# A change to a kernel

A Trainium2 kernel in raw Bass. Each change is traced through the code before it is run; then its result is given, and at the end why.

## The inputs

From the reference program:

~~~python
kernel_name = 'mk_xattn_seq_d1_seqx_r4_8f152c'
~~~

The reference program's inputs, by name, type and shape:

~~~text
x: float32 [8, 512, 256]
ctx_1024: float32 [8, 512, 256]
L0_xattn_scorer_logits: float32 [1, 512]
L0_xattn_ln1_g: float32 [256]
L0_xattn_ln1_b: float32 [256]
L0_xattn_c_attn_w: float32 [256, 768]
L0_xattn_c_attn_b: float32 [768]
L0_xattn_attn_proj_w: float32 [256, 256]
L0_xattn_attn_proj_b: float32 [256]
L0_xattn_lnx_g: float32 [256]
L0_xattn_lnx_b: float32 [256]
L0_xattn_q_attn_w: float32 [256, 256]
L0_xattn_q_attn_b: float32 [256]
L0_xattn_x_kv_w: float32 [256, 512]
L0_xattn_x_kv_b: float32 [512]
L0_xattn_x_proj_w: float32 [256, 256]
L0_xattn_x_proj_b: float32 [256]
L0_xattn_ln2_g: float32 [256]
L0_xattn_ln2_b: float32 [256]
L0_xattn_fc_w: float32 [256, 1024]
L0_xattn_fc_b: float32 [1024]
L0_xattn_mlp_proj_w: float32 [1024, 256]
L0_xattn_mlp_proj_b: float32 [256]
~~~

## The kernel

This version passes the check below. Parts that the changes do not touch are left out, as marked.

~~~python
from contextlib import ExitStack
import numpy as np
import concourse.bass as bass
from concourse import mybir
F32 = mybir.dt.float32
BF16 = mybir.dt.bfloat16
F32R = mybir.dt.float32r
ACT = mybir.ActivationFunctionType
ALU = mybir.AluOpType
AX = mybir.AxisListType
P = 128
NB, T, H = 8, 512, 256
NH = 16
HD = H // NH
INNER = 4 * H
EPS = 1e-5
SCALE = HD ** -0.5
TB = T // P
HC = H // P
FC = INNER // P
GH = 4
NG = NH // GH
HP = NH // HC
VW = HD + 1
VROW = NH * VW + (32 - VW)
STACK = 6 * HD
LAST = {"self": 0, "cross": 2}
KMAX = STACK + 3
KALL = KMAX + 2
STEP = 5
STEPS = -(-(P - 1) // STEP)
# ... lines 32 to 36 left out
PAIRS = FC // 2
GELU_CUBIC = 0.044715
TP = 2
COLS = {}
for _name, _n in (("ln1_g", HC), ("ln1_b", HC), ("lnx_g", HC), ("lnx_b", HC), ("ln2_g", HC),
                  ("ln2_b", HC), ("q1", HC), ("k1", HC), ("q2", HC), ("k2", HC), ("fc_b", FC)):
    COLS[_name] = (sum(n for _, n in COLS.values()), _n)
NCOL = sum(n for _, n in COLS.values())
# ... lines 45 to 48 left out
LEAD = GT + 6
PV_AT, ON_AT, MT_AFTER = {3: (0, 1), 5: (2, 3)}, 10, 2
RING = 3
# ... lines 52 to 64 stand in the diff
            45:dq1.0> 46:dk1.0>""",
    ("X", 0): """0:dR 2:v1.0 3:v1.1 5:tc.0 6:tc.1 7:dq1.1 7:dk1.1 18:k2.0 20:k2.1 22:R1 31:dk2.0""",
# ... lines 67 to 86 stand in the diff
          "tc": 0, "k2": 0, "ta1": 0, "dR": 0, "R1": 0, "p1": 0, "tx": 0, "q2": 0,
          "v2": -1, "R2": -1, "R3": -2, "dq2": 0, "dk2": 0,
          "ta2": -2, "p2": -2, "t2": -2, "f": -2, "u": -2, "G": -2, "y": -2, "ma": -2, "m": -2}
FIRST, END = -1, NB + 2
def planned(slot, like, i):
    beats = [[] for _ in range(BEATS)]
    for word in UNUSUAL.get((slot, like), PLAN[slot]).split():
        beat, _, names = word.partition(":")
        for name in names.split(","):
# ... lines 96 to 103 stand in the diff
def other(name):
    return name[0] + ("2" if name[1] == "1" else "1")
class Attn:
    def __init__(self, kind, like, i):
        off = 0 if kind == "self" else -1
        self.kind, self.like, self.b = kind, like + off, i + off
# ... lines 110 to 121 left out
def items(like, i):
    for slot in "XY":
        around = [attention_of(*at) for at in (beside(slot, like, i, -1), (slot, like, i), beside(slot, like, i, 1))]
        def fixed(name, position, part=None):
# ... lines 126 to 129 left out
        for beat in range(BEATS):
            for what in BEAT if (slot, like) not in EMPTY else ("plan",):
# ... lines 132 to 140 left out
                elif what == "plan":
                    for name, part, blike, b in plan[beat]:
                        yield name, part, blike, b, None, None
# ... lines 144 to 150 stand in the diff
    BEFORE[_like] = sum(n for key, n in _count.items() if "." not in key and is_dense(key))
    for _item in items(_like, _like) if _like < END else ():
        for _key in (_item[0], f"{_item[0]}.{_item[1]}"):
# ... lines 154 to 156 left out
        self.like, self.within = like, {}
# ... lines 158 to 162 left out
def ordered(like, i):
    seen = Seen(like)
# ... lines 165 to 171 left out
def block_kernel(nc, x, ctx, logits, w_qkv, w_proj1, w_q2, w_kv2, w_proj2, w_fc, w_mlp, cols, rows, out):
    with ExitStack() as stack:
        def sb(name, shape, dt=F32):
            return stack.enter_context(nc.sbuf_tensor(name, shape, dt))
        def sem(name):
            return stack.enter_context(nc.semaphore(name))
        max_scores = stack.enter_context(nc.psum_tensor("max_scores", [P, MAX_BANKS, T], F32))
        scores = stack.enter_context(nc.psum_tensor("scores", [P, EXP_BANKS, T], F32))
        pv_out = stack.enter_context(nc.psum_tensor("pv_out", [P, T], F32))
        dense = stack.enter_context(nc.psum_tensor("dense", [P, 2, T], F32))
        qkv_hi, qkv_lo = sb("qkv_hi", [P, HC, 3 * H], F32R), sb("qkv_lo", [P, HC, 3 * H], F32R)
# ... lines 183 to 187 left out
        mlp_w = sb("mlp_w", [P, FC, H])
        col = sb("col", [P, NCOL])
# ... lines 190 to 193 left out
        minus_half = sb("minus_half", [P, TB])
        x_in = sb("x_in", [P, TB, H])
        hidden1 = sb("hidden1", [P, TB, H])
        hold = sb("hold", [P, TB, H])
        hidden2 = sb("hidden2", [P, TB, H])
        normed = sb("normed", [P, TB, H])
# ... lines 200 to 220 stand in the diff
        row_max = sb("row_max", [P, 2, GH * TB])
        max_parts = sb("max_parts", [P, P], BF16)
        max_rows = sb("max_rows", [2 * GH * TB, P], BF16)
        WMAX = sum(widths("cross"))
        probs = sb("probs", [P, 2 * RING, WMAX])
# ... lines 226 to 231 stand in the diff
        mean_var = sb("mean_var", [P, TB, 2])
        var_eps = sb("var_eps", [P, TB])
        rstd = sb("rstd", [P, TB])
        mean_rstd = sb("mean_rstd", [P, TB])
# ... lines 236 to 241 stand in the diff
        ident_made = sem("ident_made")
        late_loaded = sem("late_loaded")
        bias_folded = sem("bias_folded")
        bias_added = sem("bias_added")
        qkv_hi_made = sem("qkv_hi_made")
        qkv_lo_made = sem("qkv_lo_made")
# ... lines 248 to 254 left out
        stack_loaded = {n: [sem(f"{n}_stacked_{half}") for half in range(2)] for n in ("q1", "k1", "q2", "k2")}
        max_loaded = sem("max_loaded")
        dense_made = sem("dense_made")
# ... lines 258 to 269 left out
        turned = {n: sem(f"{n}_turned") for n in ("t1", "tc", "tx", "t2", "ta1", "ta2")}
        low_turned = {n: sem(f"{n}_low_turned") for n in ("t1", "tc")}
        hi = {n: sem(f"{n}_hi") for n in stack_loaded}
        remains = {n: sem(f"{n}_rest") for n in stack_loaded}
        mid = {n: sem(f"{n}_mid") for n in stack_loaded}
        lo = {n: sem(f"{n}_lo") for n in stack_loaded}
        v_ready = {n: sem(f"{n}_ready") for n in ("v1", "v2")}
        sum_ready = {n: sem(f"{n}_sum") for n in ("p1", "p2")}
        inner_ready = sem("inner_ready")
        square_ready = sem("square_ready")
# ... lines 280 to 285 stand in the diff
        aggr_ready = {n: sem(f"aggr_{n}") for n in ("t1", "tx", "t2")}
        norm_step = {n: sem(f"norm_step_{n}") for n in ("t1", "tx", "t2")}
        norm_ready = {n: sem(f"norm_{n}") for n in ("t1", "tx", "t2")}
        gates_passed = sem("gates_passed")
        block = stack.enter_context(nc.Block())
        def wait(eng, sem_, value):
            if not (isinstance(value, int) and value <= 0):
                eng.wait_ge(sem_, value)
# ... lines 294 to 301 left out
        def released(item):
# ... lines 303 to 313 left out
            if name in v_ready:
                return v_ready[name], b * 2 + part + 1
            if name in sum_ready:
# ... lines 317 to 322 stand in the diff
        def prob_cols(kind):
            at, found = 0, []
            for k in range(TB):
                w = widths(kind)[TB - 1 - k]
                found.append((at, T - w, w))
                at += w
            return found
# ... lines 330 to 336 stand in the diff
            def load(loaded, *weights):
                for dst, src in weights:
                    sp.dma_start(dst, src.rearrange("(c p) n -> p c n", p=P)).then_inc(loaded, 16)
# ... lines 340 to 349 left out
            def rows_for_cross(n, half):
                keys, loaded = k_stack[n % 2][half], cross_rows_loaded[half]
                if n == 2:
                    sp.wait_ge(consts_dve, DVE_CONSTS)
                    for r in range(3):
                        sp.dma_start(keys[STACK + r:STACK + r + 1, :, :],
                                     key_parts[0:1, r:r + 1, :].to_broadcast([1, NH // 2, T])).then_inc(loaded, 16)
# ... lines 357 to 362 left out
            def body(like, i):
                for (name, part, blike, b, at, g), seen in ordered(like, i):
# ... lines 365 to 379 left out
                    if name in ("dq1", "dk1", "dq2", "dk2"):
# ... lines 381 to 383 left out
                        dst = (q_stack if name[0] == "q" else k_stack)[n % 2][part]
# ... lines 385 to 389 left out
                        src = parts[name[0]]
                        for p_, ready in ((0, hi), (1, mid), (2, lo)):
# ... lines 392 to 397 left out
                            for r, which in enumerate(PARTS[name[0]]):
                                if which == p_:
                                    sp.dma_start(dst[r * HD:(r + 1) * HD, :, :],
                                                 src[part * P // 2:(part + 1) * P // 2, p_].rearrange("p c t -> p (c t)")).then_inc(stack_loaded[name][part], 16)
                        if n == 1 and name == "k1" and part == 1:
                            constant_rows(1)
                    if name == "MT":
                        sp.wait_ge(max_rows_ready, at.n * NG + g + 1)
# ... lines 406 to 409 left out
                        if at.n == 1 and g == 2:
                            load(late_loaded, (proj2_w[:], w_proj2), (mlp_w[:], w_mlp))
                    if name == "m":
                        sp.wait_ge(out_ready, b * TB + part + 1)
                        sp.dma_start(out[b, part * P:(part + 1) * P, :], hidden2[:, part, :]).then_inc(out_stored, 16)
            iterations(sp, body)
            sp.wait_ge(out_stored, NB * TB * 16)
# ... lines 417 to 434 stand in the diff
                        pe.wait_ge(ready, before + t + 1)
                    last = pe.transpose(dst[:, t * P:(t + 1) * P], src[:, t, part * P:(part + 1) * P], ident[:])
                return last
            def by_feature(dst, w, at, src):
                for c in range(HC):
                    last = pe.matmul(dst, w[:, c, at:at + P], src[:, c, :], start=(c == 0), stop=(c == HC - 1))
                return last
            def split_by_feature(dst, w_hi, w_lo, at, src_hi, src_lo, low_ready, count):
                some = slice(at, at + P)
# ... lines 444 to 448 left out
                for c in range(HC):
                    last = pe.matmul(dst, w_hi[:, c, some], src_lo[:, c, :], start=False, stop=(c == HC - 1))
                return last
            def split_by_token(dst, src_hi, src_lo, w_hi, w_lo, at, t, low_ready, count):
                some, to = slice(t * P, (t + 1) * P), slice(at, at + H)
                for c in range(HC):
                    pe.matmul(dst, src_hi[:, c, some], w_hi[:, c, to], start=(c == 0), stop=False)
                    pe.matmul(dst, src_hi[:, c, some], w_lo[:, c, to], start=False, stop=False)
                pe.wait_ge(low_ready, count)
# ... lines 458 to 465 stand in the diff
            def body(like, i):
                k = 0
                recent = [x_ for x_ in items(like - 1, i - 1) if is_dense(x_[0])] if like > FIRST else []
                def claim():
                    if len(recent) >= 2:
                        wait(pe, *released(recent[-2]))
                    return (BEFORE[like] + k) % 2
                for item in items(like, i):
                    name, part, blike, b, at, g = item
                    if name == "M":
                        head, r = part // TILES, part % TILES
                        if part in (0, BEATS // 2):
                            n = "1" if at.kind == "self" else "2"
                            for of in ("q" + n, "k" + n):
                                pe.wait_ge(stack_loaded[of][part // (BEATS // 2)], (at.b + 1) * LOADS[of[0]] * 16)
# ... lines 481 to 489 left out
                        W = widths(at.kind)
                        bank = part % MAX_BANKS
                        wait(pe, max_scores_read, at.n * BEATS + part + 1 - MAX_BANKS)
                        c0 = 0
                        for q in MAX_TILES[r]:
# ... lines 495 to 499 left out
                            last = pe.matmul(max_scores[:, bank, c0 + m0:c0 + W[q]],
# ... lines 501 to 504 left out
                    elif name == "S":
# ... lines 506 to 512 left out
                        for kb in EXP_TILES[r]:
                            _, q0, w = prob_cols(at.kind)[kb]
                            last = pe.matmul(scores[:, part % EXP_BANKS, c0:c0 + w],
# ... lines 516 to 518 left out
                        last.then_inc(scores_made, 1)
                    elif name == "PV":
                        pe.wait_ge(masked, at.n * NH * 2 + (g + 1) * GH * 2 - (TB - 1 - part))
                        if part == 0:
                            if g == 0:
                                pe.wait_ge(v_ready["v1" if at.kind == "self" else "v2"], (at.b + 1) * 2)
                        c0, q0, w = prob_cols(at.kind)[part]
                        for j in range(GH):
                            head = g * GH + j
                            last = pe.matmul(pv_out[32 * j:32 * j + 32, q0:T],
                                             v_ones[at.n % 2][:, part, head * VW:head * VW + 32],
                                             probs[:, probs_slot(at, head), c0:c0 + w],
# ... lines 531 to 543 stand in the diff
                    if name == "MT":
                        pe.wait_ge(max_split, at.n * NG + g + 1)
                        last = pe.transpose(d.bitcast(BF16)[:, 0:P], max_parts[:], ident_b[:])
                    elif name == "ON":
                        pe.wait_ge(o_copied, at.n * NG + g + 1)
                        for t in range(TB):
                            last = pe.transpose(d[:, t * P:(t + 1) * P], o_turn[:, t * P:(t + 1) * P], ident[:])
                    elif name in ("t1", "tx", "t2"):
                        last = turn(d, x_in if name == "t1" else normed, part, norm_ready[name], b * TB)
                    elif name == "tc":
                        pe.wait_ge(ctx_loaded, (b + 1) * 16)
                        last = turn(d, x_in, part)
                    elif name in ("ta1", "ta2"):
# ... lines 557 to 559 left out
                        last = turn(d, attn_out, part)
                    elif name in ("q1", "k1"):
# ... lines 562 to 565 left out
                        last = split_by_feature(d, qkv_hi, qkv_lo, (name == "k1") * H + part * P, feat_a_hi, feat_a_lo,
                                                low_turned["t1"], (b + 1) * HC)
                    elif name == "q2":
                        pe.wait_ge(turned["tx"], (b + 1) * HC)
                        last = by_feature(d, q2_w, part * P, feat_b)
                    elif name == "k2":
# ... lines 572 to 574 left out
                        last = split_by_feature(d, kv2_hi, kv2_lo, part * P, feat_a_hi, feat_a_lo,
                                                low_turned["tc"], (b + 1) * HC)
                    elif name in ("v1", "v2"):
                        of = "t1" if name == "v1" else "tc"
                        pe.wait_ge(turned[of], (b + 1) * HC)
# ... lines 580 to 582 left out
                        for t in range(2):
                            last = split_by_token(d[:, t * H:(t + 1) * H], feat_a_hi, feat_a_lo, w_hi, w_lo, c0, 2 * part + t,
                                                  low_turned[of], (b + 1) * HC)
                    elif name in ("p1", "p2"):
                        if name == "p2" and part == 0 and blike == 0:
                            pe.wait_ge(late_loaded, 3 * 16)
                        pe.wait_ge(turned["ta1" if name == "p1" else "ta2"], (b + 1) * HC)
                        for t in range(2):
                            last = by_token(d[:, t * H:(t + 1) * H], feat_b,
                                            proj1_w if name == "p1" else proj2_w, 0, 2 * part + t)
# ... lines 593 to 602 stand in the diff
        @block.scalar
# ... lines 604 to 610 stand in the diff
            act.wait_ge(qkv_loaded, 16)
            for c in range(HC):
                nc.scalar.activation(qkv_hi[:, c, :], qkv_raw[:, c, :], ACT.Identity, scale=column("ln1_g", c)
                                     ).then_inc(qkv_hi_made, 1)
            def body(like, i):
                made = BEFORE[like]
                for (name, part, blike, b, at, g), seen in ordered(like, i):
                    if is_dense(name):
                        made = made + 1
                        d = dense[:, (BEFORE[like] + is_first[0]) % 2, :]
                        is_first[0] += 1
                    if name == "S":
                        head, r = part // TILES, part % TILES
# ... lines 624 to 629 stand in the diff
                            wait(act, pv_done, at.n * NG + g)
                        cols_ = prob_cols(at.kind)
                        c0, w = cols_[EXP_TILES[r][0]][0], sum(cols_[kb][2] for kb in EXP_TILES[r])
# ... lines 633 to 635 left out
                    elif name == "PV" and part == TB - 1:
                        act.wait_ge(pv_done, at.n * NG + g + 1)
                        nc.scalar.copy(o_turn[:], pv_out[:]).then_inc(o_copied, 1)
                    elif name in ("tx", "t2"):
                        ln = {"tx": "lnx", "t2": "ln2"}[name]
                        act.wait_ge(dense_made, made)
# ... lines 642 to 644 left out
                    elif name in low_turned:
                        act.wait_ge(dense_made, made)
                        nc.scalar.copy(feat_a_hi[:, part, :], d).then_inc(turned[name], 1)
                    elif name in ("ta1", "ta2"):
                        act.wait_ge(dense_made, made)
                        nc.scalar.copy(feat_b[:, part, :], d).then_inc(turned[name], 1)
                    elif name in hi:
                        if part == 0:
                            for n in "12":
                                for half in range(2):
                                    wait(act, stack_loaded[name[0] + n][half], seen(f"d{name[0]}{n}.{half}") * LOADS[name[0]] * 16)
                        if name in ("q1", "k1") and blike == 0 and part == 0:
                            act.wait_ge(bias_added, 1)
                        act.wait_ge(dense_made, made)
                        nc.scalar.activation(parts[name[0]][:, 0, part, :], d, ACT.Identity,
# ... lines 660 to 673 stand in the diff
                        act.wait_ge(cubic_ready, b * FC + 2 * part + 2)
                        nc.scalar.activation(gelu_temp[part], gelu_temp[part], ACT.Tanh,
                                             scale=GELU_CUBIC * (2 / np.pi) ** 0.5).then_inc(tanh_ready, 1)
# ... lines 677 to 682 left out
        def _(dve):
            for turn_ in range(2):
                nc.vector.memset(v_ones[turn_][:], 1.0)
            nc.vector.memset(max_parts[:], 0.0)
# ... lines 687 to 693 stand in the diff
                    lambda: nc.vector.tensor_tensor(key_rest[:, 0, :], key_bias[:], key_parts[:, 0, :], ALU.subtract),
                    lambda: nc.vector.tensor_copy(key_parts[:, 1, :], key_rest[:, 0, :]),
                    lambda: nc.vector.tensor_tensor(key_rest[:, 1, :], key_rest[:, 0, :], key_parts[:, 1, :], ALU.subtract),
                    lambda: nc.vector.tensor_copy(key_parts[:, 2, :], key_rest[:, 1, :]),
                )
                for n, step in enumerate(steps):
# ... lines 700 to 705 stand in the diff
                dve.wait_ge(kv2_split, 1)
                nc.vector.tensor_tensor(kv2_lo[:], kv2_raw, kv2_hi[:].bitcast(F32), ALU.subtract).then_inc(kv2_split, 1)
            def prepare():
                split_key_bias()
                split_kv2()
            def column(name, part):
                at = COLS[name][0] + part
# ... lines 713 to 728 stand in the diff
                wait(dve, norm_step["t2"], seen("p2.1") * 4)
                for t in range(TB):
                    last = nc.vector.bn_stats(stats[:, t, :], src[:, t, :])
                last.then_inc(stats_ready[name], 1)
                gate(dve, stats_ready[name], b + 1)
                for t in range(TB):
                    last = nc.vector.bn_aggr(mean_var[:, t, :], stats[:, t, :])
                last.then_inc(aggr_ready[name], 1)
            def body(like, i):
                made, k = BEFORE[like], 0
                for (name, part, blike, b, at, g), seen in ordered(like, i):
                    if is_dense(name):
                        made = made + 1
                        d = dense[:, (BEFORE[like] + k) % 2, :]
                        k += 1
# ... lines 744 to 749 stand in the diff
                        dve.wait_ge(max_scores_made, at.n * BEATS + part + 1)
                        c0 = 0
                        for q in MAX_TILES[r]:
                            c = j * TB + q
                            last = nc.vector.tensor_reduce(row_max[:, g % 2, c:c + 1],
# ... lines 755 to 757 left out
                        last.then_inc(max_scores_read, 1)
                        if part % GT == GT - 1:
# ... lines 760 to 763 left out
                            nc.vector.tensor_tensor(max_parts[:, n:2 * n], row_max[:, g % 2, :], max_parts[:, 0:n],
                                                    ALU.subtract).then_inc(max_split, 1)
                    elif name == "MT":
                        dve.wait_ge(dense_made, made)
                        wait(dve, max_loaded, (at.n * NG + g) * 16)
                        nc.vector.tensor_copy(max_rows[:], d.bitcast(BF16)[0:2 * GH * TB, 0:P]).then_inc(max_rows_ready, 1)
                    elif name == "ON":
                        o = d.rearrange("p (q h e) -> p q h e", q=TB, h=GH)
                        dve.wait_ge(dense_made, made)
                        nc.vector.reciprocal(recip[:, g % 2], o[:, :, :, HD]).then_inc(recip_ready, 1)
                        dve.wait_ge(recip_ready, at.n * NG + g + 1)
                        dst = attn_out[:, :, g * GH * HD:(g + 1) * GH * HD]
                        nc.vector.tensor_tensor(dst.rearrange("p q (h e) -> p q h e", h=GH), o[:, :, :, 0:HD],
                                                recip[:, g % 2].unsqueeze(3).to_broadcast([P, TB, GH, HD]),
                                                ALU.mult).then_inc(attn_ready, 1)
                    elif name in low_turned:
                        n = b * HC + part + 1
                        dve.wait_ge(turned[name], n)
                        nc.vector.tensor_tensor(feat_a_lo[:, part, :], d, feat_a_hi[:, part, :].bitcast(F32), ALU.subtract
                                                ).then_inc(low_turned[name], 1)
# ... lines 784 to 799 stand in the diff
                        for t in range(2):
                            dst = v_ones[n % 2][:, 2 * part + t, 0:NH * VW].rearrange("p (h e) -> p h e", e=VW)[:, :, 0:HD]
                            last = nc.vector.tensor_tensor(
                                dst, d[:, t * H:(t + 1) * H].rearrange("p (h e) -> p h e", e=HD),
                                bias_row(name).rearrange("p (h e) -> p h e", e=HD), ALU.add)
                        last.then_inc(v_ready[name], 1)
                    elif name in sum_ready:
                        h = hidden1 if name == "p1" else hidden2
                        dve.wait_ge(dense_made, made)
                        if part == 0:
                            dve.wait_ge(resid_ready["R1" if name == "p1" else "R2"], b + 1)
                            if name == "p2":
                                wait(dve, out_stored, seen("m") * 16)
                        hv, rv = (v[:, 2 * part:2 * part + 2, :].rearrange("p t h -> p (t h)")
                                  for v in (h, hidden1 if name == "p1" else hold))
                        nc.vector.tensor_tensor(hv, d, rv, ALU.add).then_inc(sum_ready[name], 1)
# ... lines 816 to 825 stand in the diff
                    elif name == "u":
# ... lines 827 to 837 stand in the diff
        @block.gpsimd
        def _(pool):
            nc.gpsimd.memset(ident[:], 0.0).then_inc(ident_made, 1)
# ... lines 841 to 865 left out
            def normalise(name, dst, src, b):
                gate(pool, aggr_ready[name], b + 1)
                nc.gpsimd.tensor_scalar(var_eps[:], mean_var[:, :, 1], EPS, None, ALU.add).then_inc(norm_step[name], 1)
# ... lines 869 to 871 left out
                nc.gpsimd.tensor_tensor(mean_rstd[:], mean_var[:, :, 0], rstd[:], ALU.mult).then_inc(norm_step[name], 1)
                gate(pool, norm_step[name], b * 4 + 3)
                nc.gpsimd.tensor_scalar(shift[:], mean_rstd[:], -1.0, None, ALU.mult).then_inc(norm_step[name], 1)
                gate(pool, norm_step[name], b * 4 + 4)
                for t in range(TB):
                    nc.gpsimd.tensor_scalar(dst[:, t, :], src[:, t, :], rstd[:, t:t + 1], shift[:, t:t + 1],
                                            ALU.mult, ALU.add).then_inc(norm_ready[name], 1)
            def body(like, i):
                for (name, part, blike, b, at, g), seen in ordered(like, i):
                    if name == "R2":
                        pool.wait_ge(sum_ready["p1"], (b + 1) * TP)
                        wait(pool, sum_ready["p2"], seen("p2"))
# ... lines 884 to 890 stand in the diff
                        normalise("t1", x_in, x_in, b)
                    elif name == "p1" and part == 1:
                        wait(pool, gelu_ready, seen("y"))
                        wait(pool, turned["t2"], seen("t2"))
                        normalise("tx", normed, hidden1, b)
                    elif name == "p2" and part == 1:
                        wait(pool, turned["tx"], seen("tx"))
                        normalise("t2", normed, hidden2, b)
                    elif name == "R3":
                        pool.wait_ge(norm_ready["t2"], (b + 1) * TB)
# ... lines 901 to 907 stand in the diff
                        s0 = probs_slot(at, part // TILES - 1)
                        for kb in EXP_TILES[part % TILES]:
                            c0, q0, _ = prob_cols(at.kind)[kb]
                            v = probs[:, s0:s0 + 2, c0:c0 + P]
                            nc.gpsimd.affine_select(out=v, in_=v, compare_op=ALU.is_ge, fill=0.0,
                                                    base=q0 - kb * P + LAST[at.kind], pattern=[[0, 2], [1, P]],
                                                    channel_multiplier=-1).then_inc(masked, 1)
            iterations(pool, body)
DVE_CONSTS = 7
POOL_CONSTS = 9 + 2 * STEP
IDENT = 3
def kernel(x, ctx_1024, L0_xattn_scorer_logits, L0_xattn_ln1_g, L0_xattn_ln1_b, L0_xattn_c_attn_w,
# ... lines 920 to 933 left out
    q2, q2_b = np.asarray(L0_xattn_q_attn_w), np.asarray(L0_xattn_q_attn_b)
# ... lines 935 to 951 left out
    args = [nc.dram_tensor(n, a.shape, mybir.dt.from_np(a.dtype), kind="ExternalInput").ap()
            for n, a in arrays.items()]
    args.append(nc.dram_tensor("out_y", (NB, T, H), F32, kind="ExternalOutput").ap())
    block_kernel(nc, *args)
    return run_bass_kernel_spmd(nc, [arrays], core_ids=[0]).results[0]["out_y"]
~~~

## The check

Each version is built for the chip and then run in the instruction-level simulator with its race detector on. The run must end, and the outputs must be finite and agree with the reference within bounds. A version can fail by a data race, a semaphore race, a deadlock, NaN or inf, wrong values, a read of memory that it has not written, or a refusal by the build. The simulator fills memory that was never written with NaN and refuses most reads of bytes that still belong to an earlier tile.

## Change 1, to the kernel above

~~~diff
--- before.py
+++ after.py
@@ -52,13 +52,12 @@
 BEAT = ("M", "S", "PV", "MT", "ON", "plan")
 MAX_BANKS, EXP_BANKS = 3, 2
 PLAN = {
-    "X": """7:dq2.1< 7:dk2.1< 31:dq1.0 43:dk1.0 1:L1 2:ma.3 4:m.3 8:v2.0 9:v2.1 11:t1.0 12:ta2.0 13:ta2.1 14:t1.1 15:p2.0
+    "X": """7:dq2.1< 7:dk2.1< 31:dq1.0 43:dk1.0 1:L1 8:v2.0 9:v2.1 11:t1.0 12:ta2.0 13:ta2.1 14:t1.1 15:p2.0
             17:p2.1 18:R2 19:q1.0 22:q1.1 24:k1.0 26:k1.1 26:t2.0 27:t2.1 31:f.0 33:u.0 33:f.1 35:u.1
-            35:f.2 36:G.0 38:y.0 38:u.2 38:f.3 39:R3 41:u.3 41:f.4 42:G.1 43:u.4 43:f.5 44:y.1 46:u.5
-            46:f.6 46:G.2""",
-    "Y": """7:dq1.1 7:dk1.1 31:dk2.0 43:dq2.0 0:u.6 0:y.2 0:f.7 0:dR 2:u.7 3:G.3 5:y.3 4:R1 8:v1.0 8:v1.1 11:tc.0 12:ta1.0
-            14:tc.1 14:ta1.1 16:p1.0 17:p1.1 20:k2.0 21:k2.1 22:ma.0 24:m.0 26:tx.0 27:tx.1 29:q2.0
-            32:q2.1 35:ma.1 37:m.1 43:ma.2 45:m.2""",
+            35:f.2 36:G.0 38:y.0 38:u.2 38:f.3 39:R3 41:u.3 42:G.1 44:y.1 46:ma.0 47:ma.1""",
+    "Y": """7:dq1.1 7:dk1.1 31:dk2.0 43:dq2.0 0:ma.2 0:dR 1:ma.3 3:f.4 4:R1 5:u.4 5:f.5 7:u.5 7:f.6 8:v1.0 8:G.2 9:u.6 9:f.7
+            10:v1.1 10:y.2 11:u.7 11:tc.0 12:ta1.0 12:G.3 14:tc.1 14:ta1.1 14:y.3 16:p1.0 17:p1.1 20:k2.0 21:k2.1
+            23:m.0 26:tx.0 27:tx.1 29:q2.0 32:q2.1 35:m.1 39:m.2 44:m.3""",
 }
 UNUSUAL = {
     ("Y", -1): """0:dq1.1 0:dk1.1 8:v1.0 8:v1.1 9:L1> 10:t1.0> 11:t1.1> 38:q1.0> 39:q1.1> 41:k1.0> 42:k1.1>
@@ -67,20 +66,21 @@
     ("Y", 0): "",
     ("X", 1): """0:dk2.1< 1:L1 8:v2.0 9:v2.1 10:t1.0 11:t1.1 12:ta1.0< 13:ta1.1< 14:p1.0< 15:p1.1< 18:tx.0< 19:tx.1< 20:R2 21:q2.0<
             22:q2.1< 23:dq2.0< 23:dq2.1< 25:k1.0 27:k1.1 31:dk1.0 34:q1.0 36:q1.1 43:dq1.0""",
-    ("X", NB - 1): """7:dq2.1< 7:dk2.1< 31:dk2.0 2:ma.3 4:m.3 8:v2.0 9:v2.1 12:ta2.0 13:ta2.1 15:p2.0 17:p2.1 18:R2 20:tc.0 21:tc.1
+    ("X", NB - 1): """7:dq2.1< 7:dk2.1< 31:dk2.0 8:v2.0 9:v2.1 12:ta2.0 13:ta2.1 15:p2.0 17:p2.1 18:R2 20:tc.0 21:tc.1
             23:k2.0 25:k2.1 26:t2.0 27:t2.1 31:f.0 33:u.0 33:f.1 35:u.1 35:f.2 36:G.0 38:y.0 38:u.2 38:f.3 39:R3
-            41:u.3 41:f.4 42:G.1 43:u.4 43:f.5 44:y.1 46:u.5 46:f.6 46:G.2""",
-    ("Y", NB - 1): """8:dk2.1 0:u.6 0:y.2 0:f.7 0:dR 2:u.7 3:G.3 5:y.3 4:R1 8:v2.0> 9:v2.1> 12:ta1.0 13:ta1.1 14:p1.0 15:p1.1 18:tx.0
-            19:tx.1 21:q2.0 22:q2.1 23:dq2.0 23:dq2.1 26:ma.0 28:m.0 35:ma.1 37:m.1 38:ma.2 40:m.2""",
-    ("X", NB): "0:ma.3 0:m.3",
+            41:u.3 42:G.1 44:y.1 46:ma.0 47:ma.1""",
+    ("Y", NB - 1): """8:dk2.1 0:ma.2 0:dR 1:ma.3 3:f.4 4:R1 5:u.4 5:f.5 7:u.5 7:f.6 8:v2.0> 8:G.2 9:u.6 9:f.7 10:v2.1> 10:y.2 11:u.7
+            12:ta1.0 12:G.3 13:ta1.1 14:p1.0 14:y.3 15:p1.1 18:tx.0 19:tx.1 21:q2.0 22:q2.1 23:dq2.0 23:dq2.1 26:m.0
+            28:m.1 35:m.2 38:m.3""",
+    ("X", NB): "",
     ("Y", NB): """12:ta2.0 13:ta2.1 15:p2.0 17:p2.1 18:R2 24:t2.0 25:t2.1 28:f.0 30:u.0 30:f.1 32:u.1
-            32:f.2 33:G.0 35:y.0 35:u.2 35:f.3 36:R3 38:u.3 38:f.4 39:G.1 40:u.4 40:f.5 41:y.1 43:u.5 43:f.6 43:G.2
-            45:u.6 45:y.2 45:f.7""",
-    ("X", NB + 1): """0:u.7< 0:G.3< 1:y.3< 3:ma.0< 3:m.0< 5:ma.1< 5:m.1< 8:ma.2< 8:m.2< 9:ma.3 9:m.3 12:ta2.0 12:ta2.1
-            12:p2.0 12:p2.1 12:t2.0 12:t2.1 12:f.0 12:f.1 12:u.0 12:u.1 12:f.2 12:G.0
-            12:R3 12:u.2 12:f.3 12:y.0 12:u.3 12:G.1 12:f.4 12:u.4 12:y.1 12:f.5 12:u.5 12:G.2 12:f.6
-            12:y.2 12:u.6 12:f.7 12:u.7""",
-    ("Y", NB + 1): """0:G.3 0:y.3 0:ma.0 0:m.0 0:ma.1 0:m.1 0:ma.2 0:m.2 0:ma.3 2:m.3""",
+            32:f.2 33:G.0 35:y.0 35:u.2 35:f.3 36:R3 38:u.3 39:G.1 41:y.1 42:ma.0 43:ma.1 44:ma.2 45:ma.3 46:f.4
+            47:u.4 47:f.5""",
+    ("X", NB + 1): """0:u.5< 0:f.6< 1:G.2< 2:u.6< 2:y.2< 3:f.7< 4:u.7< 5:G.3< 6:y.3< 8:m.0< 9:m.1< 10:m.2< 11:m.3<
+            12:ta2.0 12:ta2.1 12:p2.0 12:p2.1 12:t2.0 12:t2.1 12:f.0 12:f.1 12:u.0 12:u.1 12:f.2 12:G.0
+            12:R3 12:u.2 12:f.3 12:y.0 12:u.3 12:G.1 12:f.4 12:u.4 12:y.1 12:f.5 12:u.5 12:G.2 12:ma.0 12:f.6
+            12:ma.1 12:y.2 12:u.6 12:f.7 12:u.7 12:ma.2 12:G.3 12:ma.3""",
+    ("Y", NB + 1): """0:y.3 0:m.0 0:m.1 0:m.2 0:m.3""",
 }
 EMPTY = (("Y", 0), ("X", NB))
 OFFSET = {"L1": 1, "t1": 1, "q1": 1, "k1": 1, "v1": 1, "dq1": 1, "dk1": 1,
@@ -96,8 +96,6 @@
             off = {"<": -1, ">": 1}.get(name[-1], 0)
             name, _, part = name.rstrip("<>").partition(".")
             off += OFFSET[name]
-            if name in ("ma", "m") and part == "3" and slot == "X":
-                off -= 1
             if 0 <= like + off < NB:
                 beats[int(beat)].append((name, int(part or 0), like + off, i + off))
     return beats
@@ -144,7 +142,7 @@
 def probs_slot(at, head):
     return (at.n * NH // 2 + head // 2) % RING * 2 + head % 2
 def is_dense(name):
-    return name not in ("M", "S", "PV", "R1", "R2", "R3", "L1", "u", "G", "y", "ma", "dR", "dq1", "dk1", "dq2", "dk2")
+    return name not in ("M", "S", "PV", "R1", "R2", "R3", "L1", "u", "G", "y", "dR", "dq1", "dk1", "dq2", "dk2")
 STARTED, BEFORE, _count = {}, {}, {}
 for _like in range(FIRST, END + 1):
     STARTED[_like] = dict(_count)
@@ -200,21 +198,20 @@
         attn_out = sb("attn_out", [P, TB, H])
         feat_a_hi, feat_a_lo = sb("feat_a_hi", [P, HC, T], F32R), sb("feat_a_lo", [P, HC, T], F32R)
         feat_b = sb("feat_b", [P, HC, T])
-        inner = sb("inner", [P, FC, T])
-        key_bias = inner[0:1, 0, :]
-        key_rest = inner[0:1, 1:3, :]
-        key_parts = inner[0:1, 3:5, :].bitcast(BF16).rearrange("p a (b t) -> p (a b) t", t=T)
-        step_q = inner[0:STEPS, 6, :].bitcast(BF16)[:, 0:T]
-        no_bias = inner[0:3, 6, :].bitcast(BF16)[:, T:2 * T]
-        step_k = inner[0:STEPS, 7, :].bitcast(BF16)[:, 0:LAST["cross"] + T]
-        one_step_q = inner[0:STEPS, 7, :].bitcast(BF16)[:, 640:640 + P]
-        one_step_k = inner[0:STEPS, 7, :].bitcast(BF16)[:, 768:768 + P]
-        signs_both = inner[0:3, 5, :].bitcast(BF16)
+        inner = sb("inner", [P, FC // 2, T])
+        key_parts = inner[0:1, 0:2, :].bitcast(BF16).rearrange("p a (b t) -> p (a b) t", t=T)
+        step_q = inner[0:STEPS, 2, :].bitcast(BF16)[:, 0:T]
+        no_bias = inner[0:3, 2, :].bitcast(BF16)[:, T:2 * T]
+        signs_both = inner[0:3, 3, :].bitcast(BF16)
+        early = hidden2[:].rearrange("p t h -> p (t h)")
+        step_k = early[0:STEPS, 0:T].bitcast(BF16)[:, 0:LAST["cross"] + T]
+        one_step_q = early[0:STEPS, 0:T].bitcast(BF16)[:, 640:640 + P]
+        one_step_k = early[0:STEPS, 0:T].bitcast(BF16)[:, 768:768 + P]
         signs = {"minus": signs_both[:, 0:T], "plus": signs_both[:, T:2 * T]}
         parts = {s: sb(f"parts_{s}", [P, 3, HC, T], BF16) for s in "qk"}
-        rests = sb("rests", [P, HC, T])
-        rest = {"q": rests[:, 0, :], "k": rests[:, 1, :]}
-        gelu_temp = [normed[:].rearrange("p t h -> p (t h)").rearrange("p (c t) -> p c t", t=T), rests[:]] * 2
+        rest = {s: sb(f"rest_{s}", [P, HC, T]) for s in "qk"}
+        gelu_temp = [normed[:].rearrange("p t h -> p (t h)").rearrange("p (c t) -> p c t", t=T), rest["q"][:], rest["k"][:]]
+        gelu_temp.append(gelu_temp[1])
         q_stack = [[sb(f"q_stack_{k}{h}", [KSTEP, NH // 2, T], BF16) for h in range(2)] for k in range(2)]
         k_stack = [[sb(f"k_stack_{k}{h}", [KSTEP, NH // 2, T], BF16) for h in range(2)] for k in range(2)]
         v_ones = [sb(f"v_ones_{k}", [P, TB, VROW]) for k in range(2)]
@@ -226,6 +223,12 @@
         raw = probs[:].rearrange("p h w -> p (h w)")
         qkv_raw = raw[:, 0:HC * 3 * H].rearrange("p (c n) -> p c n", c=HC)
         kv2_raw = raw[:, HC * 3 * H:HC * 5 * H].rearrange("p (c n) -> p c n", c=HC)
+        key_bias = raw[0:1, HC * 5 * H:HC * 5 * H + T]
+        key_rest = raw[0:1, HC * 5 * H + T:HC * 5 * H + 3 * T].rearrange("p (c t) -> p c t", t=T)
+        inner_last = raw[:, 0:FC // 2 * T].rearrange("p (c t) -> p c t", t=T)
+        def inner_at(blike, first, n=1):
+            of = inner_last if blike == NB - 1 and first >= FC // 2 else inner
+            return of[:, first % (FC // 2):first % (FC // 2) + n, :]
         o_turn = sb("o_turn", [P, T])
         recip = sb("recip", [P, 2, TB, GH])
         stats = sb("stats", [P, TB, 6])
@@ -236,6 +239,7 @@
         shift = sb("shift", [P, TB])
         qkv_loaded = sem("qkv_loaded")
         weights_loaded = sem("weights_loaded")
+        col_loaded = sem("col_loaded")
         params_loaded = sem("params_loaded")
         consts_pool = sem("consts_pool")
         consts_dve = sem("consts_dve")
@@ -280,6 +284,7 @@
         cubic_ready = sem("cubic_ready")
         tanh_ready = sem("tanh_ready")
         gelu_ready = sem("gelu_ready")
+        half_added = sem("half_added")
         out_ready = sem("out_ready")
         resid_ready = {n: sem(f"{n}_added") for n in ("R1", "R2", "R3")}
         stats_ready = {n: sem(f"stats_{n}") for n in ("t1", "tx", "t2")}
@@ -317,6 +322,8 @@
                 return sum_ready[name], b * 2 + part + 1
             if name == "f":
                 return square_ready, b * FC + part + 1
+            if name == "ma":
+                return half_added, b * TB + part + 1
             return out_ready, b * TB + part + 1
         def mask_from(kind, q):
             return 0 if q == 0 else P * q + LAST[kind]
@@ -330,7 +337,7 @@
         @block.sync
         def _(sp):
             sp.dma_start(x_in[:], x[0].rearrange("(t p) h -> p t h", p=P)).then_inc(x_loaded, 16)
-            sp.dma_start(col[:], cols).then_inc(params_loaded, 16)
+            sp.dma_start(col[:], cols).then_inc(col_loaded, 16)
             sp.dma_start(qkv_raw, w_qkv.rearrange("(c p) n -> p c n", p=P)).then_inc(qkv_loaded, 16)
             sp.dma_start(row[:], rows.partition_broadcast(P)).then_inc(params_loaded, 16)
             sp.dma_start(key_bias[:], logits).then_inc(params_loaded, 16)
@@ -417,18 +424,21 @@
         @block.tensor
         def _(pe):
             pe.wait_ge(ident_made, IDENT)
+            pe.wait_ge(col_loaded, 16)
             pe.wait_ge(qkv_loaded, 16)
-            pe.wait_ge(params_loaded, 3 * 16)
             def ln1_b(c):
                 return col[:, COLS["ln1_b"][0] + c:COLS["ln1_b"][0] + c + 1]
             for part in range(2 * HC):
                 for c in range(HC):
-                    pe.matmul(pv_out[:, part:part + 1], qkv_raw[:, c, part * P:(part + 1) * P], ln1_b(c),
-                              start=(c == 0), stop=(c == HC - 1))
-            for c in range(HC):
-                last = pe.matmul(pv_out[:, H:2 * H], ln1_b(c).to_broadcast([P, P]), qkv_raw[:, c, 2 * H:3 * H],
-                                 start=(c == 0), stop=(c == HC - 1))
+                    last = pe.matmul(pv_out[:, part:part + 1], qkv_raw[:, c, part * P:(part + 1) * P], ln1_b(c),
+                                     start=(c == 0), stop=(c == HC - 1))
             last.then_inc(bias_folded, 1)
+            def fold_v_bias():
+                pe.wait_ge(bias_added, 1)
+                for c in range(HC):
+                    last = pe.matmul(pv_out[:, H:2 * H], ln1_b(c).to_broadcast([P, P]), qkv_raw[:, c, 2 * H:3 * H],
+                                     start=(c == 0), stop=(c == HC - 1))
+                last.then_inc(bias_folded, 1)
             def turn(dst, src, part, ready=None, before=0):
                 for t in range(TB):
                     if ready and part == 0:
@@ -458,8 +468,8 @@
                 for c in range(HC):
                     last = pe.matmul(dst, src_lo[:, c, some], w_hi[:, c, to], start=False, stop=(c == HC - 1))
                 return last
-            def by_token(dst, src, w, at, t, some=range(HC), chunks=HC):
-                for c in some:
+            def by_token(dst, src, w, at, t, chunks=HC):
+                for c in range(chunks):
                     last = pe.matmul(dst, src[:, c, t * P:(t + 1) * P], w[:, c, at:at + H],
                                      start=(c == 0), stop=(c == chunks - 1))
                 return last
@@ -531,13 +541,9 @@
                                              start=(part == 0), stop=(part == TB - 1))
                         if part == TB - 1:
                             last.then_inc(pv_done, 1)
-                    if name == "ma":
-                        bank = claim()
-                        pe.wait_ge(gelu_ready, b * PAIRS + PAIRS // 2)
-                        by_token(dense[:, bank, 0:H], inner, mlp_w, 0, part, range(FC // 2), FC)
                     if not is_dense(name):
                         continue
-                    bank = (BEFORE[like] + k) % 2 if name == "m" else claim()
+                    bank = claim()
                     recent.append(item)
                     k += 1
                     d = dense[:, bank, :]
@@ -593,10 +599,15 @@
                     elif name == "f":
                         pe.wait_ge(turned["t2"], (b + 1) * HC)
                         last = by_feature(d, fc_w, part * P, feat_b)
+                    elif name == "ma":
+                        pe.wait_ge(gelu_ready, b * PAIRS + PAIRS // 2)
+                        last = by_token(d[:, 0:H], inner, mlp_w, 0, part, FC // 2)
                     else:
                         pe.wait_ge(gelu_ready, (b + 1) * PAIRS)
-                        last = by_token(d[:, 0:H], inner, mlp_w, 0, part, range(FC // 2, FC), FC)
+                        last = by_token(d[:, 0:H], inner_at(blike, FC // 2, FC // 2), mlp_w[:, FC // 2:FC, :], 0, part, FC // 2)
                     last.then_inc(dense_made, 1)
+                    if name == "k1" and part == HC - 1 and blike == 0:
+                        fold_v_bias()
                 if like == FIRST:
                     pe.wait_ge(weights_loaded, 3 * 16)
             iterations(pe, body)
@@ -604,7 +615,7 @@
         def _(act):
             act.wait_ge(ident_made, IDENT)
             nc.scalar.activation(o_turn[:, 0:TB], minus_half[:], ACT.Exp)
-            act.wait_ge(params_loaded, 3 * 16)
+            act.wait_ge(col_loaded, 16)
             def column(name, part):
                 at = COLS[name][0] + part
                 return col[:, at:at + 1]
@@ -624,6 +635,8 @@
                         if part == 0 and at.like == 0:
                             act.wait_ge(qkv_lo_made, HC)
                             act.wait_ge(kv2_split, 2)
+                            act.wait_ge(consts_dve, DVE_CONSTS)
+                            act.wait_ge(bias_folded, 2)
                         if part % GT == 0:
                             wait(act, pv_done, at.n * NG + g - 1)
                         elif part % GT == GT // 2:
@@ -660,14 +673,14 @@
                                              bias=column(name, part)).then_inc(hi[name], 1)
                     elif name == "f":
                         act.wait_ge(dense_made, made)
-                        nc.scalar.activation(inner[:, part, :], d, ACT.Identity,
+                        nc.scalar.activation(inner_at(blike, part)[:, 0, :], d, ACT.Identity,
                                              bias=column("fc_b", part)).then_inc(inner_ready, 1)
                         pair = part // 2
                         if part % 2 == 0:
-                            wait(act, gelu_ready, b * PAIRS + max(0, pair - 1))
-                            if pair in (1, 3):
-                                for of in ("q1", "k1", "q2", "k2"):
-                                    wait(act, lo[of], seen(of))
+                            wait(act, gelu_ready, b * PAIRS + (2 if pair == 3 else 0))
+                            if pair > 0:
+                                for n in "12":
+                                    wait(act, lo["qkq"[pair - 1] + n], seen("qkq"[pair - 1] + n))
                         nc.scalar.activation(gelu_temp[pair][:, part % 2, :], d, ACT.Square,
                                              bias=column("fc_b", part)).then_inc(square_ready, 1)
                     elif name == "G":
@@ -687,7 +700,7 @@
             dve.wait_ge(ident_made, IDENT)
             nc.vector.tensor_copy(ident_b[:], ident[:]).then_inc(consts_dve, 1)
             def split_key_bias():
-                dve.wait_ge(params_loaded, 3 * 16)
+                dve.wait_ge(params_loaded, 2 * 16)
                 steps = (
                     lambda: nc.vector.tensor_scalar_mul(key_bias[:], key_bias[:], 1.0 / SCALE),
                     lambda: nc.vector.tensor_copy(key_parts[:, 0, :], key_bias[:]),
@@ -700,6 +713,16 @@
                     if n:
                         dve.wait_ge(consts_dve, n + 1)
                     step().then_inc(consts_dve, 1)
+            def split_qkv():
+                dve.wait_ge(col_loaded, 16)
+                for c in range(HC):
+                    dve.wait_ge(qkv_hi_made, c + 1)
+                    nc.vector.scalar_tensor_tensor(out=qkv_lo[:, c, :], in0=qkv_raw[:, c, :], scalar=column("ln1_g", c),
+                                                   in1=qkv_hi[:, c, :].bitcast(F32), op0=ALU.mult,
+                                                   op1=ALU.subtract).then_inc(qkv_lo_made, 1)
+                dve.wait_ge(bias_folded, 1)
+                of = slice(COLS["q1"][0], COLS["q1"][0] + 2 * HC)
+                nc.vector.tensor_tensor(col[:, of], col[:, of], pv_out[:, 0:2 * HC], ALU.add).then_inc(bias_added, 1)
             def split_kv2():
                 dve.wait_ge(weights_loaded, 3 * 16)
                 nc.vector.tensor_copy(kv2_hi[:], kv2_raw).then_inc(kv2_split, 1)
@@ -713,16 +736,6 @@
                 return col[:, at:at + 1]
             def bias_row(name):
                 return row[:, ROWS.index(name), :]
-            dve.wait_ge(params_loaded, 3 * 16)
-            for c in range(HC):
-                dve.wait_ge(qkv_hi_made, c + 1)
-                nc.vector.scalar_tensor_tensor(out=qkv_lo[:, c, :], in0=qkv_raw[:, c, :], scalar=column("ln1_g", c),
-                                               in1=qkv_hi[:, c, :].bitcast(F32), op0=ALU.mult,
-                                               op1=ALU.subtract).then_inc(qkv_lo_made, 1)
-            dve.wait_ge(bias_folded, 1)
-            of = slice(COLS["q1"][0], COLS["q1"][0] + 2 * HC)
-            nc.vector.tensor_tensor(col[:, of], col[:, of], pv_out[:, 0:2 * HC], ALU.add).then_inc(bias_added, 1)
-            nc.vector.tensor_tensor(bias_row("v1"), bias_row("v1"), pv_out[:, H:2 * H], ALU.add).then_inc(bias_added, 1)
             def statistics(name, src, b, seen):
                 wait(dve, norm_step["t1"], seen("L1") * 4)
                 wait(dve, norm_step["tx"], seen("p1.1") * 4)
@@ -744,6 +757,8 @@
                     if name == "L1":
                         dve.wait_ge(x_loaded, (b + 1) * 16)
                         statistics("t1", x_in, b, seen)
+                        if blike == 0:
+                            split_qkv()
                     elif name == "M":
                         j, r = part // TILES % GH, part % TILES
                         W = widths(at.kind)
@@ -784,16 +799,22 @@
                     elif name in hi:
                         n = b * HC + part + 1
                         if name in ("q1", "k1") and blike == 0 and part == 0:
-                            dve.wait_ge(bias_added, 2)
-                        wait(dve, lo[name], n - 1)
+                            dve.wait_ge(bias_added, 1)
+                        wait(dve, lo[name], b * HC)
                         wait(dve, lo[other(name)], seen(other(name)))
                         dve.wait_ge(hi[name], n)
-                        nc.vector.scalar_tensor_tensor(out=rest[name[0]], in0=d, scalar=column(name, part),
+                        nc.vector.scalar_tensor_tensor(out=rest[name[0]][:, part, :], in0=d, scalar=column(name, part),
                                                        in1=parts[name[0]][:, 0, part, :], op0=ALU.add,
                                                        op1=ALU.subtract).then_inc(remains[name], 1)
                         dve.wait_ge(remains[name], n)
-                        nc.vector.tensor_copy(parts[name[0]][:, 1, part, :], rest[name[0]]).then_inc(mid[name], 1)
+                        nc.vector.tensor_copy(parts[name[0]][:, 1, part, :], rest[name[0]][:, part, :]).then_inc(mid[name], 1)
                     elif name in v_ready:
+                        if name == "v1" and part == 0 and blike == 0:
+                            dve.wait_ge(params_loaded, 2 * 16)
+                            dve.wait_ge(bias_folded, 2)
+                            nc.vector.tensor_tensor(bias_row("v1"), bias_row("v1"), pv_out[:, H:2 * H], ALU.add
+                                                    ).then_inc(bias_added, 1)
+                            dve.wait_ge(bias_added, 2)
                         dve.wait_ge(dense_made, made)
                         kind = "self" if name == "v1" else "cross"
                         n = Attn(kind, blike + (kind == "cross"), b + (kind == "cross")).n
@@ -816,10 +837,16 @@
                         if part == 1:
                             dve.wait_ge(sum_ready[name], 2 * b + 2)
                             statistics("tx" if name == "p1" else "t2", h, b, seen)
-                    elif name == "m":
+                    elif name == "ma":
                         dve.wait_ge(dense_made, made)
                         if part == 0:
                             dve.wait_ge(resid_ready["R3"], b + 1)
+                        nc.vector.scalar_tensor_tensor(out=hidden2[:, part, :], in0=d[:, 0:H], scalar=0.5,
+                                                       in1=hidden2[:, part, :], op0=ALU.mult,
+                                                       op1=ALU.add).then_inc(half_added, 1)
+                    elif name == "m":
+                        dve.wait_ge(dense_made, made)
+                        dve.wait_ge(half_added, b * TB + part + 1)
                         nc.vector.scalar_tensor_tensor(out=hidden2[:, part, :], in0=d[:, 0:H], scalar=0.5,
                                                        in1=hidden2[:, part, :], op0=ALU.mult,
                                                        op1=ALU.add).then_inc(out_ready, 1)
@@ -827,11 +854,11 @@
                         dve.wait_ge(inner_ready, b * FC + part + 1)
                         dve.wait_ge(square_ready, b * FC + part + 1)
                         v = gelu_temp[part // 2][:, part % 2, :]
-                        nc.vector.scalar_tensor_tensor(out=v, in0=v, scalar=1 / GELU_CUBIC, in1=inner[:, part, :],
+                        nc.vector.scalar_tensor_tensor(out=v, in0=v, scalar=1 / GELU_CUBIC, in1=inner_at(blike, part)[:, 0, :],
                                                        op0=ALU.add, op1=ALU.mult).then_inc(cubic_ready, 1)
                     elif name == "y":
                         dve.wait_ge(tanh_ready, b * PAIRS + part + 1)
-                        v = inner[:, 2 * part:2 * part + 2, :]
+                        v = inner_at(blike, 2 * part, 2)
                         nc.vector.scalar_tensor_tensor(out=v, in0=gelu_temp[part], scalar=1.0, in1=v,
                                                        op0=ALU.add, op1=ALU.mult).then_inc(gelu_ready, 1)
             iterations(dve, body, prepare)
@@ -884,7 +911,7 @@
                         add_row(hold[:], hidden1[:], "proj2").then_inc(resid_ready["R2"], 1)
                     elif name == "R1":
                         if blike == 0:
-                            pool.wait_ge(params_loaded, 3 * 16)
+                            pool.wait_ge(params_loaded, 2 * 16)
                         pool.wait_ge(resid_loaded, (b + 1) * 16)
                         add_row(hidden1[:], hidden1[:], "proj1").then_inc(resid_ready["R1"], 1)
                     elif name == "L1":
@@ -901,7 +928,7 @@
                         add_row(hidden2[:], hidden2[:], "mlp").then_inc(resid_ready["R3"], 1)
                     elif name in lo:
                         pool.wait_ge(mid[name], b * HC + part + 1)
-                        nc.gpsimd.tensor_tensor(parts[name[0]][:, 2, part, :], rest[name[0]],
+                        nc.gpsimd.tensor_tensor(parts[name[0]][:, 2, part, :], rest[name[0]][:, part, :],
                                                 parts[name[0]][:, 1, part, :], ALU.subtract).then_inc(lo[name], 1)
                     elif name == "S" and part % (2 * TILES) >= TILES:
                         gate(pool, exp_done, at.n * BEATS + part + 1)
~~~

### Trace

1. Hunks in order.
- PLAN/UNUSUAL: `f.4`..`f.7` move after `ma.3`; `ma` and `m` get new beats.
- `planned` loses its X `ma`/`m` part-3 offset.
- `is_dense` now counts `ma`.
- `inner` shrinks from 8 to 4 chunks. Constants move to `inner[0:4]` and `hidden2` (`early`). `rest` becomes two [P,2,T] tensors and `gelu_temp` has normed, rest q, rest k, rest q.
- `key_bias`, `key_rest` and `inner_last` alias `probs` through `raw`; `inner_at` is new.
- New semaphores `col_loaded` and `half_added`, with a `released` case for `ma`.
- SP: `col` gets its own semaphore.
- PE: bias fold split in two, `by_token` simplified, `ma` a closed group.
- ACT: `col_loaded`, extra waits at the first exp, new `f` waits.
- DVE: `split_qkv` moved into L1, v bias added at v1.0, `ma` evacuated separately.
- Pool: `params_loaded` 2*16, `lo` indexed by part.

2. Load counts. `params_loaded` now receives row and key_bias, 32 in all, and the printed waits on it all ask 2*16. `col` increments `col_loaded` by 16. PE, ACT and DVE (`split_qkv`) wait for 16 before reading it. The later DVE `column` reads follow on the same queue. The row is read in `v1` after its own wait and on Pool in R1 after its wait. Counts agree.

3. Does the half-size `inner` lose data before `ma` has read it? For a middle block, X has f.0-f.3, y.0 at 38, y.1 at 44, then ma.0 46, ma.1 47, Y ma.2 0, ma.3 1, f.4 3. f.4 writes `inner[:,0]`. ACT first waits `dense_made >= made`, where `made` counts f.4 itself and all dense items before it, `ma.3` included. The Trainium skill's TensorE page says matmuls complete in program order, so ma's reads are finished. PE also waited `gelu_ready` b*4+2, so DVE's y.0/y.1 precede. Closed.

4. The next block's f.0 writes `inner[:,0]` at X 31, while m of the prior block reads the second half there. m.3 is at Y 44 of the prior iteration (38 in Y NB-1), and f.0's `dense_made` covers it. For like NB+1, block 6 has `m.3<` at 11 and block 7 begins at 12. Closed.

5. Last block: blike is 9-2=7=NB-1, so f.4..f.7 go to `inner_last`, raw elements 0..2047. The order is f.4, f.5, ma.0, f.6, ma.1, f.7, ma.2, ma.3, and `ma` reads `inner` chunks 0..3, untouched by those writes. Can f.4 overwrite probabilities still in use? ta2 for block 7 precedes, needing ON, `o_copied`, `pv_done`, and PV had waited `masked`. f.4 waits for a dense item after ta2. Both f, u, y and m call `inner_at` with the same blike, so the address agrees: `first % 4` gives 0 for m with n=4. Blocks 6 and below use `inner`. Closed.

6. `gelu_temp`: f.2 (pair 1) writes rest q and waits `lo` q1/q2; f.4 (pair 2) writes rest k and waits `lo` k; f.6 (pair 3) writes rest q, waits `lo` q and `gelu_ready` b*4+2, which means y.1 finished reading pair 1. y.2 is at Y 10 and y.3 at Y 14. The next DVE writes of the rests are k2.0 at Y 20 and q2.0 at Y 29, after y had waited `tanh_ready` and after DVE's own `gate(dve, stats_ready[name], b + 1)` in p1.1 at Y 17, which covers y's reads. In the X slot q1.1 is at 22 and f.2 at 35. Normed: tx's normalise at p1.1 (Y 17) waits `gelu_ready` for y seen, y.3 having been issued at 14. No cycle, since y.3 needs only G.3 at 12.

7. `rest` per part: `wait(dve, lo[name], b * HC)` covers both parts of the previous block; within a block part 1 has its own bytes. Pool reads `rest[..][:, part, :]` after `mid`. The other name's `lo` is waited too. Holds.

8. `ma` as dense: it takes a bank by `claim()`, and the item two later waits `half_added` b*4+part+1, incremented once per part by DVE. ACT, DVE and PE all derive `made` and bank from `is_dense`. Four dense items are added per steady iteration, an even number, so bank parity in a repeated body stays. The group uses start at c=0 and stop at 3, complete by itself. The m group reads `mlp_w[:, 4:8]` with local c 0..3: chunks match. hidden2 receives 0.5*first half, then 0.5*second half; m waits `half_added`, and ma part 0 waits R3. The sum is the same up to rounding.

9. Does `ma` modify hidden2 before t2's normalise reads it? R3 on Pool waits `norm_ready["t2"]`, and ma waits R3. The next p2 at X 15 waits `out_stored` for all m seen, now all four from Y. Closed.

10. Startup. PE folds q/k into pv_out[:,0:4] and increments to 1. DVE adds and makes `bias_added` 1. PE's `fold_v_bias` waits that, so its write to the same bank does not meet DVE's read. It increments to 2; DVE at v1.0 waits 2, adds, and makes `bias_added` 2. k1.1 of block 0 is in slot X of like -1 (beat 26) and v1.0 in Y beat 8: no cycle. The second `bias_added` increment cannot satisfy an earlier wait for 1 out of order. The first PV waits `v_ready`, after DVE's read of pv_out.

11. Aliases in `raw`: qkv 0..1535, kv2 1536..2559, key_bias 2560..3071, key_rest 3072..4095. probs holds 6*WMAX, more than 6*1024. The first exp waits `qkv_lo_made`, `kv2_split` 2, `consts_dve` 7 (ident_b plus six steps) and `bias_folded` 2, covering every reader including PE's late fold.

12. `early` in hidden2: step_k takes 514 bf16, one_step_q 640..767, one_step_k 768..895, disjoint within 1024. The first hidden2 write after the constants is p2.0 of block 0 at X 15 of like 2, behind cross attention 0, whose keys need the copied rows. The explicit row-load waits and the Pool fills are left out. key_parts, step_q and signs in chunks 0..3 are next overwritten by f.0 to f.3 from X 31 on, later still. Questions here stay with unseen but name-based lines.

13. Space: inner loses 8 KiB per partition, rests gain 4 KiB; the total falls.

14. Forecast: no fault found. The riskiest new access is f.4 overwriting `inner[:,0]`, closed by `act.wait_ge(dense_made, made)` counting `ma.3`; the last block is closed by `inner_last`. Remaining doubt sits in omitted startup waits. A pass is expected.

Verdict before the run: it passes the check (chance of passing: 84 in 100).

### Result

The version passed the check. It also gave the right result on a Trainium2 chip.

## Why change 1 passed

A near version failed with a data race:

~~~text
RaceCondition: Single-core race (core 0)
READ(feat_b) without proper synchronization with prior op WRITE(feat_b) which is Activation instruction #291, but this READ is only synchronized with Activation instructions through #289.
Prior Instruction I-10493 : ACT TensorCopy wait:S[dense_made]>=113 out=[dt.float32@feat_b_set:[[1024, 128], [1, 512]]] in=[dt.float32@dense_set:[[1024, 128], [1, 512]]]  update:S[ta1_turned]++1
[cut]
~~~

From that version to this one:

~~~diff
--- before.py
+++ after.py
@@ -56,6 +56,6 @@
             17:p2.1 18:R2 19:q1.0 22:q1.1 24:k1.0 26:k1.1 26:t2.0 27:t2.1 31:f.0 33:u.0 33:f.1 35:u.1
             35:f.2 36:G.0 38:y.0 38:u.2 38:f.3 39:R3 41:u.3 42:G.1 44:y.1 46:ma.0 47:ma.1""",
-    "Y": """7:dq1.1 7:dk1.1 31:dk2.0 43:dq2.0 0:ma.2 0:dR 1:ma.3 3:f.4 4:R1 5:u.4 5:f.5 7:u.5 8:v1.0 8:G.2 9:v1.1 10:y.2
-            10:f.6 11:tc.0 12:ta1.0 12:u.6 13:f.7 14:tc.1 14:ta1.1 15:u.7 16:p1.0 17:p1.1 17:G.3 19:y.3 20:k2.0 21:k2.1
+    "Y": """7:dq1.1 7:dk1.1 31:dk2.0 43:dq2.0 0:ma.2 0:dR 1:ma.3 3:f.4 4:R1 5:u.4 5:f.5 7:u.5 7:f.6 8:v1.0 8:G.2 9:u.6 9:f.7
+            10:v1.1 10:y.2 11:u.7 11:tc.0 12:ta1.0 12:G.3 14:tc.1 14:ta1.1 14:y.3 16:p1.0 17:p1.1 20:k2.0 21:k2.1
             23:m.0 26:tx.0 27:tx.1 29:q2.0 32:q2.1 35:m.1 39:m.2 44:m.3""",
 }
@@ -70,6 +70,6 @@
             23:k2.0 25:k2.1 26:t2.0 27:t2.1 31:f.0 33:u.0 33:f.1 35:u.1 35:f.2 36:G.0 38:y.0 38:u.2 38:f.3 39:R3
             41:u.3 42:G.1 44:y.1 46:ma.0 47:ma.1""",
-    ("Y", NB - 1): """8:dk2.1 0:ma.2 0:dR 1:ma.3 3:f.4 4:R1 5:u.4 5:f.5 7:u.5 8:v2.0> 8:G.2 9:v2.1> 10:y.2 10:f.6 12:ta1.0 12:u.6
-            13:ta1.1 13:f.7 14:p1.0 15:p1.1 15:u.7 17:G.3 18:tx.0 19:tx.1 19:y.3 21:q2.0 22:q2.1 23:dq2.0 23:dq2.1 26:m.0
+    ("Y", NB - 1): """8:dk2.1 0:ma.2 0:dR 1:ma.3 3:f.4 4:R1 5:u.4 5:f.5 7:u.5 7:f.6 8:v2.0> 8:G.2 9:u.6 9:f.7 10:v2.1> 10:y.2 11:u.7
+            12:ta1.0 12:G.3 13:ta1.1 14:p1.0 14:y.3 15:p1.1 18:tx.0 19:tx.1 21:q2.0 22:q2.1 23:dq2.0 23:dq2.1 26:m.0
             28:m.1 35:m.2 38:m.3""",
     ("X", NB): "",
~~~

The tightest place is `feat_b`, shared by t2, ta1, ta2 and tx. `f` reads it through `by_feature(d, fc_w, part * P, feat_b)`, while `ta1` overwrites it through `nc.scalar.copy(feat_b[:, part, :], d)`. All of a block's `f` reads must be issued before the next `ta1.0`.

In the passing Y plan `7:f.6` and `9:f.7` precede `12:ta1.0`. ACT's `act.wait_ge(dense_made, made)` for ta1.0 then counts f.7. The TensorE page says matmuls complete in program order, so f.7's reads are over.

The near version had `10:f.6`, `12:ta1.0`, `13:f.7`. There ta1.0's wait does not count f.7. f.7 itself waits for the old `turned["t2"]` and, through `claim()`, for the item two back, which is tc.0 if no `MT` or `ON` item, whose placement is left out, falls between. The message shows an ACT write that updates `ta1_turned`, ahead of a read of `feat_b` ordered only through #289. The reading instruction is cut from the message, but f.7 is the reader that fits: p1 waits for `turned["ta1"]`, and f.7 is the only reader of `feat_b` that the diff moves from behind ta1.0 to ahead of it. A further wait before f.7's read would not have helped: f.7 needs t2's features, and ta1.0 replaces chunk 0 of them. The overwrite has to come after f.7. The Y NB-1 plan had the same order and was corrected in the same way.

The rule comes from the code's buffer sharing and waits, with the PE completion order from the skill page.

The trace in hindsight. The forecast was right, but the trace never checked `feat_b`, the buffer on which the near version failed. Steps 3 to 6 closed `inner`, the probability alias, `gelu_temp` and normed with sound waits, and they carried the verdict.

Step 1 is false in "`f.4`..`f.7` move after `ma.3`": for block 7 the X NB+1 plan puts f.4 and f.5 before `12:ma.0`, f.6 before ma.1 and f.7 before ma.2. Step 5 gives that order correctly.

Step 11's "more than 6*1024" rests on `widths`, which is left out, and step 12 rests on left-out loads and fills. The pass settles the startup doubts for the simulator; the chip result was right as well.

To carry over. When a hand-written schedule moves reads of a shared scratch buffer later, list every writer of that buffer and check that the last old read is issued before the next overwrite and is counted by the overwriter's wait.
